# A change to a kernel

A Trainium2 kernel in raw Bass. Each change is traced through the code before it is run; then its result is given, and at the end why.

## The inputs

The reference program's inputs, by name, type and shape:

~~~text
x: float32 [4, 256, 256]
ctx_2048: float32 [4, 256, 256]
L0_ffn_gate_w: float32 [64, 256]
L0_ffn_e_bias: float32 [64]
L0_ffn_gate_proj: float32 [64, 176, 256]
L0_ffn_up_proj: float32 [64, 176, 256]
L0_ffn_down_proj: float32 [64, 256, 176]
L0_ffn_shared_gate_w: float32 [352, 256]
L0_ffn_shared_up_w: float32 [352, 256]
L0_ffn_shared_down_w: float32 [256, 352]
~~~

## The kernel

This version passes the check below. Parts that the changes do not touch are left out, as marked.

~~~python
import concourse.bass as bass
from concourse import mybir
from contextlib import ExitStack
def xattn_moe_kernel(
    nc: bass.Bass,
    x: bass.AP,
    ctx_kn: bass.AP,
    gate_kn: bass.AP,
    e_bias: bass.AP,
    w_gu: bass.AP,
    w_down: bass.AP,
    ws_gu: bass.AP,
# ... lines 13 to 16 left out
):
    fp32, bf16, fp16, i32 = mybir.dt.float32, mybir.dt.bfloat16, mybir.dt.float16, mybir.dt.int32
    ALU = mybir.AluOpType
    ACT = mybir.ActivationFunctionType
    X = mybir.AxisListType.X
    P = 128
    T, H = x.shape
    BATCH = ctx_kn.shape[0]
    E = gate_kn.shape[1]
    I = w_down.shape[1]
# ... lines 27 to 32 stand in the diff
    ROW = H + E
    LN_EPS, FP8_MAX, ACT_EPS, W_EPS, SCALE = 1e-5, 448.0, 1e-4, 1e-6, 2.5
    I0, I1 = 96, I - 96
    MAX_SLOTS = (T * TOPK + E * (P - 1)) // P
    R = 4
# ... lines 38 to 43 left out
    with ctx:
        def sb(name, shape, dt=fp32):
            return ctx.enter_context(nc.sbuf_tensor(name, shape, dt))
        def sem(name):
            return ctx.enter_context(nc.semaphore(name))
        ident = sb("ident", [P, P])
        ident_bf = sb("ident_bf", [P, P], bf16)
# ... lines 51 to 54 left out
        tie = sb("tie", [P, NGROUP, NGROUP])
# ... lines 56 to 59 left out
        x_sb = sb("x_sb", [P, C, H])
        c_sb = sb("c_sb", [P, BATCH * KB, H])
        gate_sb = sb("gate_sb", [P, KB, E])
        bias_sb = sb("bias_sb", [P, E])
# ... lines 64 to 66 left out
        stats = sb("stats", [P, C, 6])
        mv = sb("mv", [P, C, 2])
        var_e = sb("var_e", [P, C])
        std = sb("std", [P, C])
        rstd = sb("rstd", [P, C])
        nt = sb("nt", [P, C])
        early = sb("early", [P, 3 * C * H])
        ln = early[:, 0:C * H].rearrange("p (c h) -> p c h", c=C)
        qv = early[:, C * H:2 * C * H]
        qm = early[:, 2 * C * H:3 * C * H]
        xq = sb("xq", [P, C, H], bf16)
        cq = sb("cq", [P, BATCH * KB, H], bf16)
        amax = sb("amax", [P, C * KB])
        qs = sb("qs", [P, C * KB])
        dq = sb("dq", [P, C * KB])
        camax = sb("camax", [P, C * KB])
        cmx = sb("cmx", [16, 1])
        cdiag = sb("cdiag", [16, 16])
# ... lines 85 to 90 stand in the diff
        xfT = sb("xfT", [P, C, KB, P])
        scores = sb("scores", [P, C, E])
        choice = sb("choice", [P, C, E])
        gtop = sb("gtop", [P, C * NGROUP, 8])
        gsc = sb("gsc", [P, C, NGROUP])
        gcmp = sb("gcmp", [P, C, NGROUP, NGROUP])
        geq = sb("geq", [P, C, NGROUP, NGROUP])
        grank = sb("grank", [P, C * NGROUP])
        gmask = sb("gmask", [P, C * NGROUP])
        masked = sb("masked", [P, C, E])
        top8 = sb("top8", [P, C, 8])
        replaced = sb("replaced", [P, C, E])
        mask = sb("mask", [P, C, E])
        mask_bf = sb("mask_bf", [P, C, E], bf16)
# ... lines 105 to 107 left out
        cnt = sb("cnt", [E, 1])
        ntl = sb("ntl", [E, 1])
        ntl_bf = sb("ntl_bf", [E, P], bf16)
        base = sb("base", [P, E])
        cum_col = sb("cum_col", [E, 1])
        pos = sb("pos", [P, C, E])
        pos8 = sb("pos8", [P, C, 8])
        posj = sb("posj", [P, C, 8])
        posp = sb("posp", [P, C, 8])
# ... lines 117 to 123 stand in the diff
        padv = sb("padv", [P, COLS])
        idx_tab = sb("idx_tab", [P, COLS], i32)
        slot_tab = sb("slot_tab", [1, COLS + 1], i32)
        quads_f = sb("quads_f", [1, 2])
        s_silu = sb("s_silu", [P, 2, I])
        s_up = sb("s_up", [P, 2, I])
        s_int = sb("s_int", [P, 2, I])
        s_iT = sb("s_iT", [I0, 2, 2, P])
        s_out = sb("s_out", [P, 2, H])
        fin = sb("fin", [P, C, H])
        gu_ring = sb("gu_ring", [P, R, KB * GU])
        d0_ring = sb("d0_ring", [I0, R, H])
        d1_ring = sb("d1_ring", [I1, R, H])
        rows = sb("rows", [P, R, ROW])
        wcol = sb("wcol", [P, R])
        gidx = sb("gidx", [P, R], i32)
        sidx = sb("sidx", [P, R], i32)
        rT = sb("rT", [P, 2, KB, P])
        silu = sb("silu", [P, 2, I])
        inter = sb("inter", [P, 2, I])
        iT = sb("iT", [I0, 2, 2, P])
        y = sb("y", [P, R, H])
# ... lines 146 to 164 stand in the diff
        acc_in = [sem(f"acc_in{a}") for a in range(2)]
        pool_go = sem("pool_go")
        wcol_ok = sem("wcol_ok")
        gidx_ok, sidx_ok = sem("gidx_ok"), sem("sidx_ok")
        rT_ps, rT_ok, gu_ps, silu_ok, inter_ok, iT_ps, iT_ok, out_ps, y_ok = (
            sem(n) for n in ("rT_ps", "rT_ok", "gu_ps", "silu_ok", "inter_ok", "iT_ps", "iT_ok", "out_ps", "y_ok"))
        acc_ld = [sem(f"acc_ld{c}") for c in range(C)]
        y_sum, done = sem("y_sum"), sem("done")
        block = ctx.enter_context(nc.Block())
        def chunks(dram, cols=None):
            return dram[0:T, 0:(cols or dram.shape[1])].rearrange("(c p) h -> p c h", p=P)
        MADE = 17
        def expert_of(eng, slot):
            return eng.value_load(slot_tab[0:1, bass.ds(slot, 1)], min_val=0, max_val=E - 1)
        def load_gu(eng, e, r):
            eng.dma_start(gu_ring[:, r, :], w_gu[bass.ds(e, 1), :, :].rearrange("a p n -> (a p) n")).then_inc(gu_in[r], 16)
        def load_down(eng, e, r):
            eng.dma_start(d0_ring[:, r, :], w_down[bass.ds(e, 1), 0:I0, :].rearrange("a i h -> (a i) h")).then_inc(d_in[r], 16)
            eng.dma_start(d1_ring[:, r, :], w_down[bass.ds(e, 1), I0:I, :].rearrange("a i h -> (a i) h")).then_inc(d_in[r], 16)
# ... lines 184 to 190 stand in the diff
            pool.indirect_dma_start(
                out=rows[:, r, :], out_offset=None, in_=xfw,
                in_offset=bass.IndirectOffsetOnAxis(ap=gidx[:, r:r + 1], axis=0),
                bounds_check=T + P - 1, oob_is_err=True).then_inc(row_in[r], 16)
        def add_chunk(pool, c):
            pool.wait_ge(sh_outc, c + 1)
            pool.tensor_tensor(fin[:, c, :], s_out[:, c % 2, :], x1[:, c, :], ALU.add).then_inc(sh_fin, 1)
# ... lines 198 to 203 stand in the diff
                act.wait_ge(sh_fin, c - 1)
            act.activation(s_out[:, c % 2, :], OB[c % 2][:, 0:H], ACT.Copy).then_inc(sh_outc, 1)
        def copy_rows(v, e, r, b):
            v.tensor_copy(wcol[:, r:r + 1], rows[:, r, bass.ds(e + H, 1)]).then_inc(wcol_ok, 1)
            v.tensor_copy(rT[:, b, :, :], XT[b][:, 0:H].rearrange("p (k t) -> p k t", k=KB)).then_inc(rT_ok, 1)
        def combine(v, r, count):
            v.wait_ge(silu_ok, count)
            v.wait_ge(wcol_ok, count)
            v.scalar_tensor_tensor(inter[:, r % 2, :], silu[:, r % 2, :], wcol[:, r:r + 1],
                                   GB[r % 2][:, I:GU], ALU.mult, ALU.mult).then_inc(inter_ok, 1)
        def turn(pe, src, b, to):
            pe.transpose(to[0:I0, 0:P], src[:, b, 0:I0], ident[:, :])
# ... lines 216 to 222 stand in the diff
            sp.dma_start(sd0_sb[:, :, :], ws_down[:, 0:I0, :].rearrange("a i h -> i a h")).then_inc(ld_sh, 16)
            sp.dma_start(sd1_sb[:, :, :], ws_down[:, I0:I, :].rearrange("a i h -> i a h")).then_inc(ld_sh, 16)
            sp.wait_ge(made, MADE)
            sp.dma_start(xfw[T:T + P, :], zeros[:, :]).then_inc(rows_st, 16)
            sp.wait_ge(xf_ok, C)
            sp.dma_start(chunks(xfw, H), xf[:, :, :]).then_inc(rows_st, 16)
            sp.wait_ge(cw_ok, 1)
            sp.dma_start(xfw[0:T, H:ROW].rearrange("(c p) h -> p c h", p=P), cw[:, :, :]).then_inc(rows_st, 16)
            sp.wait_ge(tabs_ok, 1)
# ... lines 232 to 236 left out
            with sp.Fori(0, QUADS) as i:
                with sp.If(i < quads):
                    for r in range(R):
                        e = expert_of(sp, i * R + (r + R))
                        sp.wait_ge(gu_ps, i * R + (r + 1))
                        load_gu(sp, e, r)
                        sp.wait_ge(out_ps, i * R + (r + 1))
                        load_down(sp, e, r)
            for r in range(R):
                sp.wait_ge(gu_in[r], quads * 16 + 16)
                sp.wait_ge(d_in[r], quads * 32 + 32)
            for a in range(2):
                sp.wait_ge(acc_in[a], quads * (16 * R // 2) + 32)
            for c in range(C):
                sp.dma_start(y0[:, c, :], acc[0][c * P:(c + 1) * P, :]).then_inc(acc_ld[c], 16)
                sp.dma_start(y1[:, c, :], acc[1][c * P:(c + 1) * P, :]).then_inc(acc_ld[c], 16)
            for c in range(C):
                sp.wait_ge(y_sum, c + 1)
                sp.dma_start(out[c * P:(c + 1) * P, :], y0[:, c, :]).then_inc(done, 16)
            sp.wait_ge(done, 16 * C)
        @block.gpsimd
        def _(pool):
            steps = [0]
            def step(ins):
                steps[0] += 1
                ins.then_inc(made, 1)
            def cut(t, pattern, mult, op, fill):
                pool.affine_select(out=t, in_=t, compare_op=op, fill=fill, base=0, pattern=pattern,
                                   channel_multiplier=mult).then_inc(made, 1)
# ... lines 266 to 279 left out
            cut(tie[:, :, :], [[1, NGROUP], [-1, NGROUP]], 0, ALU.is_gt, 0.0)
            step(pool.iota(iota_row[:, :], pattern=[[1, COLS]], base=0, channel_multiplier=0,
                           allow_small_or_imprecise_dtypes=True))
            step(pool.iota(iota_k[:, :, :], pattern=[[1, COLS], [0, TOPK]], base=0, channel_multiplier=0,
                           allow_small_or_imprecise_dtypes=True))
            step(pool.iota(part_pad[:, :], pattern=[[0, 1]], base=T + 1, channel_multiplier=1,
                           allow_small_or_imprecise_dtypes=True))
            step(pool.iota(token1[:, :], pattern=[[P, C]], base=1, channel_multiplier=1,
                           allow_small_or_imprecise_dtypes=True))
            assert steps[0] == MADE
# ... lines 290 to 306 stand in the diff
                pool.wait_ge(gidx_ok, R + f + 1)
                gather(pool, f)
            quads = quads_of(pool)
            with pool.Fori(0, QUADS) as i:
                with pool.If(i < quads):
                    for r in range(R):
                        pool.wait_ge(rT_ok, i * R + (r + 3))
                        pool.wait_ge(gidx_ok, i * R + (r + AHEAD + 1))
                        gather(pool, (r + 2) % R)
# ... lines 316 to 319 left out
                        pool.indirect_dma_start(
                            out=acc[r % 2], out_offset=bass.IndirectOffsetOnAxis(ap=sidx[:, r:r + 1], axis=0),
                            in_=y[:, r, :], in_offset=None, bounds_check=T + P - 1, oob_is_err=True,
                            compute_op=ALU.add).then_inc(acc_in[r % 2], 16)
            for r in range(R):
                pool.wait_ge(row_in[r], quads * 16 + (32 if r < 2 else 16))
        @block.scalar
        def _(act):
# ... lines 328 to 362 stand in the diff
            quads = quads_of(act)
            with act.Fori(0, QUADS) as i:
                with act.If(i < quads):
                    for r in range(R):
# ... lines 367 to 369 left out
                        act.activation(silu[:, (r + 1) % 2, :], GB[(r + 1) % 2][:, 0:I], ACT.Silu).then_inc(silu_ok, 1)
        @block.vector
        def _(v):
            made_by = [0]
            def step(ins):
                made_by[0] += 1
# ... lines 376 to 505 stand in the diff
            step(v.tensor_scalar(ntl[:, :], cnt[:, :], ROUND, ROUND, ALU.add, ALU.subtract))
            settle()
            v.tensor_copy(ntl_bf[:, :], ntl[:, 0:1].to_broadcast([E, P])).then_inc(ntl_ok, 1)
            v.wait_ge(cum_ps, 1)
            step(v.tensor_scalar(base[:, :], bank[1][:, E:2 * E], float(P), 1.0, ALU.mult, ALU.add))
            step(v.tensor_copy(cum_col[:, :], bank[1][0:E, 2 * E:2 * E + 1]))
            step(v.tensor_scalar(quads_f[:, 0:1], bank[1][0:1, E - 1:E], 1.0 / R, (R - 1.0) / R - 0.375, ALU.mult, ALU.add))
            settle()
            step(v.tensor_tensor(pos[:, :, :], bank[0][:, :].rearrange("p (c e) -> p c e", c=C),
                                 base[:, :].unsqueeze(1).to_broadcast([P, C, E]), ALU.add))
            v.tensor_scalar(slot_ge[:, :], iota_row[0:E, :], cum_col[:, 0:1], None, ALU.is_ge).then_inc(ge_ok, 1)
# ... lines 517 to 531 left out
            for c in range(C):
                v.tensor_tensor(oh_s[:, c, :, :], posj_h[:, c, :].unsqueeze(1).to_broadcast([P, COLS, TOPK]),
                                iota_k[:, :, :], ALU.is_equal).then_inc(ohs_ok, 1)
                v.tensor_tensor(oh_p[:, c, :, :], posp_h[:, c, :].unsqueeze(1).to_broadcast([P, P, TOPK]),
                                iota_k[:, 0:P, :], ALU.is_equal).then_inc(ohp_ok, 1)
# ... lines 537 to 546 left out
            v.tensor_tensor(cw[:, :, :], cw[:, :, :], winv[:, :].unsqueeze(2).to_broadcast([P, C, E]), ALU.mult).then_inc(cw_ok, 1)
            v.wait_ge(slot_ps, 1)
            step(v.tensor_scalar(slot_tab[:, 0:COLS], bank[1][0:1, 256:256 + COLS], E - 1.0, None, ALU.min))
            step(v.tensor_scalar(slot_tab[:, COLS:COLS + 1], quads_f[:, 0:1], ROUND, ROUND, ALU.add, ALU.subtract))
            v.wait_ge(tab_ps, 1)
            step(v.tensor_scalar(padv[:, :], bank[0][:, 0:COLS], 0.0, part_pad[:, 0:1], ALU.is_equal, ALU.mult))
            settle()
            v.scalar_tensor_tensor(idx_tab[:, :], bank[0][:, 0:COLS], -1.0, padv[:, :], ALU.add, ALU.add).then_inc(tabs_ok, 1)
            v.wait_ge(tabs_ok, 1)
# ... lines 556 to 561 stand in the diff
                v.tensor_copy(gidx[:, f:f + 1], idx_tab[:, R + f:R + f + 1]).then_inc(gidx_ok, 1)
            combine(v, 0, 1)
            with v.Fori(0, QUADS) as i:
                with v.If(i < quads):
                    for r in range(R):
# ... lines 567 to 571 left out
                        v.tensor_copy(gidx[:, g:g + 1], idx_tab[:, bass.ds(i * R + (r + AHEAD), 1)]).then_inc(gidx_ok, 1)
# ... lines 573 to 575 left out
                        v.tensor_copy(y[:, r, :], OB[r % 2][:, 0:H]).then_inc(y_ok, 1)
            for c in range(C):
                v.wait_ge(acc_ld[c], 32)
                v.tensor_tensor(y0[:, c, :], y0[:, c, :], y1[:, c, :], ALU.add).then_inc(y_sum, 1)
        @block.tensor
        def _(pe):
            pe.wait_ge(made, MADE)
            pe.wait_ge(camax_ok, 1)
# ... lines 584 to 622 stand in the diff
                ins.then_inc(sh_gu, 1)
            def shared_down(u):
                c, h = u // 2, u % 2
                pe.wait_ge(sh_iTc, u + 1)
                if h == 0 and c >= 2:
                    pe.wait_ge(sh_outc, c - 1)
                pe.matmul(OB[c % 2][:, 0:H], s_iT[0:I0, u % 2, 0, :], sd0_sb[:, h, :], start=(h == 0), stop=False)
                ins = pe.matmul(OB[c % 2][:, 0:H], s_iT[0:I1, u % 2, 1, :], sd1_sb[:, h, :], start=False, stop=(h == 1))
                if h == 1:
                    ins.then_inc(sh_out, 1)
            def shared_unit(u):
                if u + 1 < 2 * C:
                    shared_gu(u + 1)
                if u >= 1:
                    shared_down(u - 1)
# ... lines 638 to 644 stand in the diff
                                  start=(d == 0), stop=(d == c))
                for c in range(C):
                    ins = pe.matmul(bank[1][0:E, 0:1], mask_bf[:, c, :], ones_bf[:, 0:1], start=(c == 0), stop=(c == C - 1))
                ins.then_inc(cnt_ps, 1)
            def cumulate():
                pe.wait_ge(ntl_ok, 1)
                pe.matmul(bank[1][:, 0:2 * E], ntl_bf[:, :], trie_bf[:, :, :].rearrange("p a e -> p (a e)"), start=True, stop=True)
                pe.matmul(bank[1][0:E, 2 * E:2 * E + 1], trie_bf[:, 0, :], ntl_bf[:, 0:1], start=True, stop=True).then_inc(cum_ps, 1)
            def slot_experts():
                pe.wait_ge(ge_ok, 1)
                pe.matmul(bank[1][0:1, 256:256 + COLS], ones_f[0:E, 0:1], slot_ge[:, :], start=True, stop=True).then_inc(slot_ps, 1)
            def places():
                for n in range(C * 8):
                    c = n // 8
                    if n % 8 == 0:
                        pe.wait_ge(ohj_ok, c + 1)
                        pe.wait_ge(ohp_ok, c + 1)
# ... lines 662 to 668 stand in the diff
                shared_unit(u)
                if u in between:
                    between[u]()
            shared_down(2 * C - 1)
            def turn_rows(r, b):
                for k in range(KB):
                    ins = pe.transpose(XT[b][:, k * P:(k + 1) * P], rows[:, r, k * P:(k + 1) * P], ident[:, :])
                ins.then_inc(rT_ps, 1)
            def gate_up(r, b):
                for k in range(KB):
                    ins = pe.matmul(GB[b][:, 0:GU], rT[:, b, k, :], gu_ring[:, r, k * GU:(k + 1) * GU],
                                    start=(k == 0), stop=(k == KB - 1))
                ins.then_inc(gu_ps, 1)
# ... lines 682 to 689 left out
            with pe.Fori(0, QUADS) as i:
                with pe.If(i < quads):
                    for r in range(R):
# ... lines 693 to 703 left out
                        pe.matmul(OB[b][:, 0:H], iT[0:I1, b, 1, :], d1_ring[:, r, :], start=False, stop=True).then_inc(out_ps, 1)
def kernel(x, ctx_2048, L0_ffn_gate_w, L0_ffn_e_bias, L0_ffn_gate_proj, L0_ffn_up_proj, L0_ffn_down_proj,
# ... lines 706 to 735 left out
    ins = [nc.dram_tensor(k, v.shape, mybir.dt.from_np(v.dtype), kind="ExternalInput").ap() for k, v in host.items()]
# ... lines 737 to 742 left out
~~~

## The check

Each version is built for the chip and then run in the instruction-level simulator with its race detector on. The run must end, and the outputs must be finite and agree with the reference within bounds. A version can fail by a data race, a semaphore race, a deadlock, NaN or inf, wrong values, a read of memory that it has not written, or a refusal by the build. The simulator fills memory that was never written with NaN and refuses most reads of bytes that still belong to an earlier tile. The race detector takes semaphore waits and drains, with what follows from them, as order. Queue order serves between TensorE's matmuls and transposes, except in the row-tile case below; on another engine it does not order a compute instruction's write after an earlier compute instruction's read, whatever the distance. It also counts as data races, when nothing orders them, two engines on one PSUM bank and 32-partition quadrant, reads included; two matmuls from different row tiles of one tiling mode into one bank and quadrant; and two Pool instructions in which different Q7 cores both read or both write the same 16 partitions, the cores being counted from each operand's start partition. A wait on an engine's compute instruction covers its earlier compute instructions. Most reads of SBUF or PSUM bytes last written under another tensor's name are refused, padding included.

## Change 1, to the kernel above

~~~diff
--- before.py
+++ after.py
@@ -27,6 +27,7 @@
     GU = 2 * I
     C = T // P
     CPB = C // BATCH
+    HC = C // 2
     KB = H // P
     TOPK, NGROUP, TOPG = 8, 8, 4
     GSZ = E // NGROUP
@@ -85,6 +86,10 @@
         cqs = sb("cqs", [P, C * KB])
         cdq = sb("cdq", [P, C * KB])
         dqq = sb("dqq", [P, C, KB, KB])
+        early_c = sb("early_c", [P, 2 * C * H])
+        cv = early_c[:, 0:C * H]
+        cm = early_c[:, C * H:2 * C * H]
+        att = sb("att", [P, 2, H])
         xqT = sb("xqT", [P, C, KB, P], bf16)
         x1 = sb("x1", [P, C, H])
         xf = sb("xf", [P, C, H])
@@ -117,7 +122,7 @@
         posj_h = sb("posj_h", [P, C, 8], fp16)
         posp_h = sb("posp_h", [P, C, 8], fp16)
         iota_k = sb("iota_k", [P, COLS, TOPK], fp16)
-        oh_p = sb("oh_p", [P, C, P, TOPK], fp16)
+        oh_p = early_c[:, 0:C * P * TOPK // 2].bitcast(fp16).rearrange("p (c q k) -> p c q k", c=C, k=TOPK)
         oh_s = early[:, 0:C * 8 * COLS // 2].bitcast(fp16).rearrange("p (c j k) -> p c j k", c=C, k=TOPK)
         oh_j = sb("oh_j", [P, C, COLS, TOPK], fp16)
         slot_ge = sb("slot_ge", [E, COLS])
@@ -146,19 +151,22 @@
         y0, y1 = x_sb, c_sb
         bank = [ctx.enter_context(nc.psum_tensor(f"bank{b}", [P, 512], fp32)) for b in range(8)]
         XT, GB, IT, OB = bank[0:2], bank[2:4], bank[4:6], bank[6:8]
-        ld_x, ld_c, ld_gate, ld_bias, ld_sh = (sem(n) for n in ("ld_x", "ld_c", "ld_gate", "ld_bias", "ld_sh"))
+        ld_x = [sem(f"ld_x{h}") for h in range(2)]
+        ld_c, ld_gate, ld_bias, ld_sh = (sem(n) for n in ("ld_c", "ld_gate", "ld_bias", "ld_sh"))
+        cqs_ok, dqq_ok = sem("cqs_ok"), sem("dqq_ok")
         made = sem("made")
         dve = sem("dve")
         ln_var, ln_std = sem("ln_var"), sem("ln_std")
-        camax_ok, camaxT_ok, cmx_ok, cbc_ok = (sem(n) for n in ("camax_ok", "camaxT_ok", "cmx_ok", "cbc_ok"))
+        camax_ok, camaxT_ok, cmx_v, cmx_ok, cbc_ok = (sem(n) for n in ("camax_ok", "camaxT_ok", "cmx_v", "cmx_ok", "cbc_ok"))
+        cv_ok, cm_ok, cq_ok, t_ok, tx_ok = (sem(n) for n in ("cv_ok", "cm_ok", "cq_ok", "t_ok", "tx_ok"))
         xq_ok, xqT_ps, xqT_ok, att_ps, att_used = (sem(n) for n in ("xq_ok", "xqT_ps", "xqT_ok", "att_ps", "att_used"))
         xf_ok, xfT_ps, xfT_ok, logit_ps, score_ok = (sem(n) for n in ("xf_ok", "xfT_ps", "xfT_ok", "logit_ps", "score_ok"))
         mask_ok, cnt_ps, ntl_ok, cum_ps = (sem(n) for n in ("mask_ok", "cnt_ps", "ntl_ok", "cum_ps"))
         ohs_ok, ohj_ok, ohp_ok = (sem(n) for n in ("ohs_ok", "ohj_ok", "ohp_ok"))
         tab_ps, ge_ok, slot_ps, tabs_ok = (sem(n) for n in ("tab_ps", "ge_ok", "slot_ps", "tabs_ok"))
         rows_st, cw_ok, zero_ok = sem("rows_st"), sem("cw_ok"), sem("zero_ok")
-        sh_gu, sh_act, sh_int, sh_iT, sh_iTc, sh_out, sh_outc, sh_fin = (
-            sem(n) for n in ("sh_gu", "sh_act", "sh_int", "sh_iT", "sh_iTc", "sh_out", "sh_outc", "sh_fin"))
+        sh_gu, sh_act, sh_up, sh_int, sh_iT, sh_iTc, sh_out, sh_outc, sh_fin = (
+            sem(n) for n in ("sh_gu", "sh_act", "sh_up", "sh_int", "sh_iT", "sh_iTc", "sh_out", "sh_outc", "sh_fin"))
         row_in = [sem(f"row_in{r}") for r in range(R)]
         gu_in = [sem(f"gu_in{r}") for r in range(R)]
         d_in = [sem(f"d_in{r}") for r in range(R)]
@@ -184,7 +192,7 @@
         def quads_of(eng):
             return eng.value_load(slot_tab[0:1, COLS:COLS + 1], min_val=1, max_val=QUADS)
         ONE_HOTS_AT = {8: [0, 1, 2], 9: [3, 4, 5], 10: [6, 7]}
-        FIRST_ROWS_AT = 12
+        VECTOR_FROM = 12
         def gather(pool, r):
             pool.wait_ge(rows_st, 48)
             pool.sem_inc(pool_go, 1)
@@ -198,6 +206,9 @@
         def copy_iT(eng, to, b):
             eng.activation(to[0:I0, b, 0, :], IT[b][0:I0, 0:P], ACT.Copy)
             return eng.activation(to[0:I1, b, 1, :], IT[b][0:I1, P:2 * P], ACT.Copy)
+        def vector_out(v, c):
+            v.wait_ge(sh_out, c + 1)
+            v.tensor_tensor(fin[:, c, :], OB[c % 2][:, 0:H], x1[:, c, :], ALU.add).then_inc(sh_fin, 1)
         def shared_out(act, c):
             act.wait_ge(sh_out, c + 1)
             if c >= 2:
@@ -216,7 +227,9 @@
             return pe.transpose(to[0:I1, P:2 * P], src[:, b, I0:I], ident[:, :])
         @block.sync
         def _(sp):
-            sp.dma_start(x_sb[:, :, :], chunks(x)).then_inc(ld_x, 16)
+            for h in range(2):
+                sp.dma_start(x_sb[:, h * HC:(h + 1) * HC, :],
+                             x[h * HC * P:(h + 1) * HC * P, :].rearrange("(c p) n -> p c n", p=P)).then_inc(ld_x[h], 16)
             sp.dma_start(gate_sb[:, :, :], gate_kn.rearrange("(k p) e -> p k e", p=P)).then_inc(ld_gate, 16)
             sp.dma_start(bias_sb[:, :], e_bias.partition_broadcast(P)).then_inc(ld_bias, 16)
             sp.dma_start(sgu_sb[:, :, :], ws_gu.rearrange("a p n -> p a n")).then_inc(ld_sh, 16)
@@ -290,17 +303,25 @@
             for a in range(2):
                 pool.dma_start(acc[a][T:T + P, :], zeros[:, 0:H]).then_inc(acc_in[a], 16)
             pool.dma_start(chunks(acc[1]), zeros[:, 0:H].unsqueeze(1).to_broadcast([P, C, H])).then_inc(acc_in[1], 16)
-            for u in range(2 * C):
-                pool.wait_ge(sh_act, 2 * (u + 1))
+            pool.wait_ge(cv_ok, C * KB)
+            pool.wait_ge(cm_ok, 1)
+            pool.tensor_tensor(cv[:, :], cv[:, :], cm[:, :], ALU.add).then_inc(cq_ok, 1)
+            pool.wait_ge(cq_ok, 1)
+            pool.tensor_tensor(cq[:, :, :].rearrange("p a n -> p (a n)"), cv[:, :], cm[:, :], ALU.subtract).then_inc(cq_ok, 1)
+            for c in range(C):
+                pool.wait_ge(t_ok, KB * (c + 1))
+                pool.tensor_tensor(att[:, c % 2, :], att[:, c % 2, :], x_sb[:, c, :], ALU.add).then_inc(tx_ok, 1)
+            for u in range(VECTOR_FROM):
+                pool.wait_ge(sh_act, u + 1)
+                pool.wait_ge(sh_up, u + 1)
                 pool.tensor_tensor(s_int[:, u % 2, :], s_silu[:, u % 2, :], s_up[:, u % 2, :], ALU.mult).then_inc(sh_int, 1)
                 if u % 2 == 0 and u >= 4:
                     add_chunk(pool, u // 2 - 2)
-                if u == FIRST_ROWS_AT:
-                    for r in range(R):
-                        pool.wait_ge(gidx_ok, r + 1)
-                        gather(pool, r)
-            add_chunk(pool, C - 2)
-            add_chunk(pool, C - 1)
+            add_chunk(pool, VECTOR_FROM // 2 - 2)
+            for r in range(R):
+                pool.wait_ge(gidx_ok, r + 1)
+                gather(pool, r)
+            add_chunk(pool, VECTOR_FROM // 2 - 1)
             pool.wait_ge(sh_fin, C)
             pool.dma_start(chunks(acc[0]), fin[:, :, :]).then_inc(acc_in[0], 16)
             for f in range(2):
@@ -328,35 +349,51 @@
             act.dma_start(c_sb[:, :, :], ctx_kn.rearrange("b (k p) n -> p (b k) n", p=P)).then_inc(ld_c, 16)
             act.wait_ge(ln_var, 1)
             act.activation(std[:, :], var_e[:, :], ACT.Sqrt).then_inc(ln_std, 1)
-            for b in range(2):
-                act.wait_ge(xqT_ps, b + 1)
-                act.activation(xqT[:, 4 * b:4 * b + 4, :, :], bank[2 + b][:, :].bitcast(bf16).rearrange(
-                    "p (c k t) -> p c k t", c=4, k=KB), ACT.Copy).then_inc(xqT_ok, 1)
-            act.wait_ge(ln_var, 2)
-            act.activation(std[:, :], var_e[:, :], ACT.Sqrt).then_inc(ln_std, 1)
-            for b in range(C // 2):
-                act.wait_ge(xfT_ps, b + 1)
-                act.activation(xfT[:, 2 * b:2 * b + 2, :, :], bank[b][:, :].rearrange(
-                    "p (c k t) -> p c k t", c=2, k=KB), ACT.Copy).then_inc(xfT_ok, 1)
-            act.wait_ge(logit_ps, 1)
-            act.activation(scores[:, :, :], bank[4][:, :].rearrange("p (c e) -> p c e", c=C), ACT.Sigmoid).then_inc(score_ok, 1)
+            act.wait_ge(cqs_ok, 1)
+            act.wait_ge(ld_c, 16)
+            for s in range(C * KB):
+                a, n = s // KB, s % KB
+                act.activation(cv[:, s * P:(s + 1) * P], c_sb[:, a, n * P:(n + 1) * P], ACT.Copy,
+                               scale=cqs[:, s:s + 1]).then_inc(cv_ok, 1)
+            act.wait_ge(dqq_ok, 1)
+            for h in range(2):
+                act.wait_ge(xqT_ps, h + 1)
+                act.activation(xqT[:, h * HC:(h + 1) * HC, :, :], bank[2 + h][:, :].bitcast(bf16).rearrange(
+                    "p (c k t) -> p c k t", c=HC, k=KB), ACT.Copy).then_inc(xqT_ok, 1)
+                for c in range(h * HC, (h + 1) * HC):
+                    act.wait_ge(att_ps, 2 * c + 1)
+                    if c >= 2:
+                        act.wait_ge(att_used, c - 1)
+                    for n in range(KB):
+                        act.activation(att[:, c % 2, n * P:(n + 1) * P], bank[4 + c % 2][:, n * P:(n + 1) * P], ACT.Copy,
+                                       scale=dqq[:, c, 0, n:n + 1]).then_inc(t_ok, 1)
+            for h in range(2):
+                act.wait_ge(ln_var, 2 + h)
+                act.activation(std[:, h * HC:(h + 1) * HC], var_e[:, h * HC:(h + 1) * HC], ACT.Sqrt).then_inc(ln_std, 1)
+            for h in range(2):
+                for b in range(h * HC // 2, (h + 1) * HC // 2):
+                    act.wait_ge(xfT_ps, b + 1)
+                    act.activation(xfT[:, 2 * b:2 * b + 2, :, :], bank[b][:, :].rearrange(
+                        "p (c k t) -> p c k t", c=2, k=KB), ACT.Copy).then_inc(xfT_ok, 1)
+                act.wait_ge(logit_ps, h + 1)
+                act.activation(scores[:, h * HC:(h + 1) * HC, :], bank[4 + h][:, 0:HC * E].rearrange(
+                    "p (c e) -> p c e", c=HC), ACT.Sigmoid).then_inc(score_ok, 1)
             for u in range(2 * C):
                 act.wait_ge(sh_gu, u + 1)
                 if u >= 2:
                     act.wait_ge(sh_int, u - 1)
                 act.activation(s_silu[:, u % 2, :], GB[u % 2][:, 0:I], ACT.Silu).then_inc(sh_act, 1)
-                act.activation(s_up[:, u % 2, :], GB[u % 2][:, I:GU], ACT.Copy).then_inc(sh_act, 1)
+                if u < VECTOR_FROM:
+                    act.activation(s_up[:, u % 2, :], GB[u % 2][:, I:GU], ACT.Copy).then_inc(sh_up, 1)
                 act.wait_ge(sh_iT, u + 1)
                 copy_iT(act, s_iT, u % 2).then_inc(sh_iTc, 1)
-                if u % 2 == 0 and u >= 4:
+                if u % 2 == 0 and 4 <= u < VECTOR_FROM + 2:
                     shared_out(act, u // 2 - 2)
                 if u in ONE_HOTS_AT:
                     for c in ONE_HOTS_AT[u]:
                         act.wait_ge(ohs_ok, c + 1)
                         act.activation(oh_j[:, c, :, :], oh_s[:, c, :, :], ACT.Copy,
                                        scale=token1[:, c:c + 1]).then_inc(ohj_ok, 1)
-            shared_out(act, C - 2)
-            shared_out(act, C - 1)
             act.wait_ge(gu_ps, 1)
             act.activation(silu[:, 0, :], GB[0][:, 0:I], ACT.Silu).then_inc(silu_ok, 1)
             act.wait_ge(tabs_ok, 1)
@@ -376,130 +413,156 @@
                 ins.then_inc(dve, 1)
             def settle():
                 v.wait_ge(dve, made_by[0])
-            def norm_stats(src, n):
-                for c in range(C):
+            def norm_stats(src, c0, c1):
+                for c in range(c0, c1):
                     step(v.bn_stats(stats[:, c, :], src[:, c, :]))
                 settle()
-                for c in range(C):
+                for c in range(c0, c1):
                     step(v.bn_aggr(mv[:, c, :], stats[:, c, :]))
                 settle()
-                v.tensor_scalar(var_e[:, :], mv[:, :, 1], LN_EPS, None, ALU.add).then_inc(ln_var, 1)
+                v.tensor_scalar(var_e[:, c0:c1], mv[:, c0:c1, 1], LN_EPS, None, ALU.add).then_inc(ln_var, 1)
+            def norm_rstd(c0, c1, n):
+                cs = slice(c0, c1)
                 v.wait_ge(ln_var, n)
                 v.wait_ge(ln_std, n)
-                step(v.reciprocal(rstd[:, :], std[:, :]))
-                settle()
-                step(v.tensor_tensor(nt[:, :], rstd[:, :], rstd[:, :], ALU.mult))
-                settle()
-                step(v.tensor_tensor(nt[:, :], nt[:, :], var_e[:, :], ALU.mult))
-                settle()
-                step(v.tensor_scalar(nt[:, :], nt[:, :], -0.5, 1.5, ALU.mult, ALU.add))
-                settle()
-                step(v.tensor_tensor(rstd[:, :], rstd[:, :], nt[:, :], ALU.mult))
+                step(v.reciprocal(rstd[:, cs], std[:, cs]))
+                settle()
+                step(v.tensor_tensor(nt[:, cs], rstd[:, cs], rstd[:, cs], ALU.mult))
+                settle()
+                step(v.scalar_tensor_tensor(nt[:, cs], nt[:, cs], -0.5, var_e[:, cs], ALU.mult, ALU.mult))
+                settle()
+                step(v.scalar_tensor_tensor(rstd[:, cs], nt[:, cs], 1.5, rstd[:, cs], ALU.add, ALU.mult))
                 settle()
             def normalise(dst, src, c):
                 return v.tensor_scalar(dst[:, c, :], src[:, c, :], mv[:, c, 0:1], rstd[:, c:c + 1],
                                        ALU.subtract, ALU.mult)
-            def quantise(dst, src, scale):
-                seg = "p (s n) -> p s n"
-                step(v.tensor_tensor(qv[:, :].rearrange(seg, n=P), src, scale.unsqueeze(2).to_broadcast([P, C * KB, P]), ALU.mult))
-                settle()
-                step(v.tensor_scalar(qm[:, :].bitcast(i32), qv[:, :].bitcast(i32), 0x7F800000, None, ALU.bitwise_and))
-                settle()
-                step(v.tensor_scalar(qm[:, :], qm[:, :], 2.0 ** -6, 1.5 * 2.0 ** 20, ALU.max, ALU.mult))
-                settle()
-                step(v.tensor_tensor(qv[:, :], qv[:, :], qm[:, :], ALU.add))
-                settle()
-                return v.tensor_tensor(dst, qv[:, :].rearrange(seg, n=P), qm[:, :].rearrange(seg, n=P), ALU.subtract)
-            def scales(src, floor, mul, div):
+            def magnitude(to, of):
+                step(v.tensor_scalar(to.bitcast(i32), of.bitcast(i32), 0x7F800000, None, ALU.bitwise_and))
+                settle()
+                return v.tensor_scalar(to, to, 2.0 ** -6, 1.5 * 2.0 ** 20, ALU.max, ALU.mult)
+            def scales(src, floor, mul, div, to):
                 step(v.tensor_scalar(div[:, :], src, floor, None, ALU.max))
                 settle()
                 step(v.reciprocal(mul[:, :], div[:, :]))
                 settle()
-                step(v.tensor_scalar(mul[:, :], mul[:, :], FP8_MAX, None, ALU.mult))
-                step(v.tensor_scalar(div[:, :], div[:, :], 1.0 / FP8_MAX, None, ALU.mult))
-                settle()
+                v.tensor_scalar(mul[:, :], mul[:, :], FP8_MAX, None, ALU.mult).then_inc(to, 1)
+                v.tensor_scalar(div[:, :], div[:, :], 1.0 / FP8_MAX, None, ALU.mult).then_inc(to, 1)
+            for h in range(2):
+                v.wait_ge(ld_x[h], 16)
+                for c in range(h * HC, (h + 1) * HC):
+                    step(v.bn_stats(stats[:, c, :], x_sb[:, c, :]))
+            settle()
+            for c in range(C):
+                step(v.bn_aggr(mv[:, c, :], stats[:, c, :]))
+            settle()
+            v.tensor_scalar(var_e[:, :], mv[:, :, 1], LN_EPS, None, ALU.add).then_inc(ln_var, 1)
             v.wait_ge(ld_c, 16)
             v.tensor_reduce(camax[:, :], c_sb[:, :, :].rearrange("p a (n m) -> p (a n) m", m=P), X, ALU.max,
                             apply_absolute_value=True).then_inc(camax_ok, 1)
+            norm_rstd(0, C, 1)
+            for c in range(HC):
+                step(normalise(ln, x_sb, c))
             v.wait_ge(camaxT_ok, 1)
-            step(v.tensor_reduce(cmx[:, :], bank[0][0:16, 0:P], X, ALU.max))
-            settle()
+            v.tensor_reduce(cmx[:, :], bank[0][0:16, 0:P], X, ALU.max).then_inc(cmx_v, 1)
+            v.wait_ge(cmx_v, 1)
             v.tensor_scalar(cdiag[:, :], ident[0:16, 0:16], cmx[:, 0:1], None, ALU.mult).then_inc(cmx_ok, 1)
+            for c in range(HC, C):
+                step(normalise(ln, x_sb, c))
             v.wait_ge(cbc_ok, 1)
-            scales(bank[1][:, 0:C * KB], W_EPS, cqs, cdq)
-            step(quantise(cq[:, :, :].rearrange("p a (n m) -> p (a n) m", m=P),
-                          c_sb[:, :, :].rearrange("p a (n m) -> p (a n) m", m=P), cqs[:, :]))
-            v.wait_ge(ld_x, 16)
-            norm_stats(x_sb, 1)
-            for c in range(C):
-                step(normalise(ln, x_sb, c))
-            settle()
-            step(v.tensor_reduce(amax[:, :], ln[:, :, :].rearrange("p c (k m) -> p (c k) m", m=P), X, ALU.max,
-                                 apply_absolute_value=True))
-            settle()
-            scales(amax[:, :], ACT_EPS, qs, dq)
-            quantise(xq[:, :, :].rearrange("p c (k m) -> p (c k) m", m=P),
-                     ln[:, :, :].rearrange("p c (k m) -> p (c k) m", m=P), qs[:, :]).then_inc(xq_ok, 1)
+            scales(bank[1][:, 0:C * KB], W_EPS, cqs, cdq, cqs_ok)
+            ln_seg = ln.rearrange("p c (k m) -> p (c k) m", m=P)
+            step(v.tensor_reduce(amax[:, :], ln_seg, X, ALU.max, apply_absolute_value=True))
+            settle()
+            scales(amax[:, :], ACT_EPS, qs, dq, dve)
+            made_by[0] += 2
+            settle()
+            for h in range(2):
+                ss, es = slice(h * C, (h + 1) * C), slice(h * HC * H, (h + 1) * HC * H)
+                step(v.tensor_tensor(qv[:, es].rearrange("p (s n) -> p s n", n=P), ln_seg[:, ss, :],
+                                     qs[:, ss].unsqueeze(2).to_broadcast([P, C, P]), ALU.mult))
+                settle()
+                step(magnitude(qm[:, es], qv[:, es]))
+                settle()
+                step(v.tensor_tensor(qv[:, es], qv[:, es], qm[:, es], ALU.add))
+                settle()
+                v.tensor_tensor(xq[:, h * HC:(h + 1) * HC, :].rearrange("p c n -> p (c n)"), qv[:, es], qm[:, es],
+                                ALU.subtract).then_inc(xq_ok, 1)
+                if h == 0:
+                    v.wait_ge(cv_ok, C * KB)
+                    magnitude(cm[:, :], cv[:, :]).then_inc(cm_ok, 1)
+            v.wait_ge(cqs_ok, 2)
             for h in range(CPB):
-                step(v.tensor_tensor(
+                v.tensor_tensor(
                     dqq[:, h::CPB, :, :], dq[:, :].rearrange("p (c k) -> p c k", k=KB)[:, h::CPB, :].unsqueeze(3)
-                    .to_broadcast([P, BATCH, KB, KB]), cdq[:, :].rearrange("p (b k n) -> p b k n", b=BATCH, k=KB), ALU.mult))
-            settle()
-            for c in range(C):
-                v.wait_ge(att_ps, c + 1)
-                ps = bank[4 + c % 4][:, :].rearrange("p (k n) -> p k n", k=KB)
-                for k in range(KB):
-                    for n in range(KB):
-                        cols = slice(n * P, (n + 1) * P)
-                        ins = v.scalar_tensor_tensor(x1[:, c, cols], ps[:, k, cols], dqq[:, c, k, n:n + 1],
-                                                     (x_sb if k == 0 else x1)[:, c, cols], ALU.mult, ALU.add)
-                        if (k, n) == (KB - 1, KB - 1):
-                            ins.then_inc(att_used, 1)
-                        else:
-                            step(ins)
-                    if k == 0:
-                        settle()
+                    .to_broadcast([P, BATCH, KB, KB]), cdq[:, :].rearrange("p (b k n) -> p b k n", b=BATCH, k=KB),
+                    ALU.mult).then_inc(dqq_ok, 1)
+            v.wait_ge(dqq_ok, CPB)
+            def attend(c):
+                v.wait_ge(att_ps, 2 * c + 2)
+                v.wait_ge(tx_ok, c + 1)
+                for n in range(KB):
+                    cols = slice(n * P, (n + 1) * P)
+                    ins = v.scalar_tensor_tensor(x1[:, c, cols], bank[6 + c % 2][:, cols], dqq[:, c, 1, n:n + 1],
+                                                 att[:, c % 2, cols], ALU.mult, ALU.add)
+                    if n == KB - 1:
+                        ins.then_inc(att_used, 1)
+                    else:
+                        step(ins)
+            for c in range(HC):
+                attend(c)
+            v.wait_ge(att_used, HC)
+            settle()
+            norm_stats(x1, 0, HC)
+            attend(HC)
+            norm_rstd(0, HC, 2)
+            for c in range(HC):
+                normalise(xf, x1, c).then_inc(xf_ok, 1)
+            for c in range(HC + 1, C):
+                attend(c)
             v.wait_ge(att_used, C)
             settle()
-            norm_stats(x1, 2)
-            for c in range(C):
+            norm_stats(x1, HC, C)
+            norm_rstd(HC, C, 3)
+            for c in range(HC, C):
                 normalise(xf, x1, c).then_inc(xf_ok, 1)
-            v.wait_ge(score_ok, 1)
             v.wait_ge(ld_bias, 16)
-            step(v.tensor_tensor(choice[:, :, :], scores[:, :, :], bias_sb[:, :].unsqueeze(1).to_broadcast([P, C, E]), ALU.add))
-            settle()
-            for c in range(C):
-                for g in range(NGROUP):
-                    step(v.max(gtop[:, c * NGROUP + g, :], choice[:, c, g * GSZ:(g + 1) * GSZ]))
-            settle()
-            step(v.tensor_tensor(gsc[:, :, :].rearrange("p c g -> p (c g)"), gtop[:, :, 0], gtop[:, :, 1], ALU.add))
-            settle()
-            shape = [P, C, NGROUP, NGROUP]
-            other, own = gsc[:, :, :].unsqueeze(2).to_broadcast(shape), gsc[:, :, :].unsqueeze(3).to_broadcast(shape)
-            step(v.tensor_tensor(gcmp[:, :, :, :], other, own, ALU.is_gt))
-            step(v.tensor_tensor(geq[:, :, :, :], other, own, ALU.is_equal))
-            settle()
-            step(v.tensor_tensor(geq[:, :, :, :], geq[:, :, :, :], tie[:, :, :].unsqueeze(1).to_broadcast(shape), ALU.mult))
-            settle()
-            step(v.tensor_tensor(gcmp[:, :, :, :], gcmp[:, :, :, :], geq[:, :, :, :], ALU.add))
-            settle()
-            step(v.tensor_reduce(grank[:, :], gcmp[:, :, :, :].rearrange("p c g o -> p (c g) o"), X, ALU.add))
-            settle()
-            step(v.tensor_scalar(gmask[:, :], grank[:, :], float(TOPG), None, ALU.is_lt))
-            settle()
-            step(v.tensor_tensor(masked[:, :, :].rearrange("p c (g s) -> p (c g) s", s=GSZ),
-                                 choice[:, :, :].rearrange("p c (g s) -> p (c g) s", s=GSZ),
-                                 gmask[:, :].unsqueeze(2).to_broadcast([P, C * NGROUP, GSZ]), ALU.mult))
-            settle()
-            for c in range(C):
-                step(v.max(top8[:, c, :], masked[:, c, :]))
-            settle()
-            for c in range(C):
-                step(v.match_replace(replaced[:, c, :], top8[:, c, :], masked[:, c, :], -3.0e38))
-            settle()
-            v.tensor_tensor(mask_bf[:, :, :], replaced[:, :, :], masked[:, :, :], ALU.not_equal).then_inc(mask_ok, 1)
-            step(v.tensor_tensor(mask[:, :, :], replaced[:, :, :], masked[:, :, :], ALU.not_equal))
-            settle()
+            for h in range(2):
+                cs, gs = slice(h * HC, (h + 1) * HC), slice(h * HC * NGROUP, (h + 1) * HC * NGROUP)
+                v.wait_ge(score_ok, h + 1)
+                step(v.tensor_tensor(choice[:, cs, :], scores[:, cs, :], bias_sb[:, :].unsqueeze(1).to_broadcast([P, HC, E]), ALU.add))
+                settle()
+                for c in range(h * HC, (h + 1) * HC):
+                    for g in range(NGROUP):
+                        step(v.max(gtop[:, c * NGROUP + g, :], choice[:, c, g * GSZ:(g + 1) * GSZ]))
+                settle()
+                step(v.tensor_tensor(gsc[:, cs, :].rearrange("p c g -> p (c g)"), gtop[:, gs, 0], gtop[:, gs, 1], ALU.add))
+                settle()
+                shape = [P, HC, NGROUP, NGROUP]
+                other, own = gsc[:, cs, :].unsqueeze(2).to_broadcast(shape), gsc[:, cs, :].unsqueeze(3).to_broadcast(shape)
+                step(v.tensor_tensor(gcmp[:, cs, :, :], other, own, ALU.is_gt))
+                step(v.tensor_tensor(geq[:, cs, :, :], other, own, ALU.is_equal))
+                settle()
+                step(v.tensor_tensor(geq[:, cs, :, :], geq[:, cs, :, :], tie[:, :, :].unsqueeze(1).to_broadcast(shape), ALU.mult))
+                settle()
+                step(v.tensor_tensor(gcmp[:, cs, :, :], gcmp[:, cs, :, :], geq[:, cs, :, :], ALU.add))
+                settle()
+                step(v.tensor_reduce(grank[:, gs], gcmp[:, cs, :, :].rearrange("p c g o -> p (c g) o"), X, ALU.add))
+                settle()
+                step(v.tensor_scalar(gmask[:, gs], grank[:, gs], float(TOPG), None, ALU.is_lt))
+                settle()
+                step(v.tensor_tensor(masked[:, cs, :].rearrange("p c (g s) -> p (c g) s", s=GSZ),
+                                     choice[:, cs, :].rearrange("p c (g s) -> p (c g) s", s=GSZ),
+                                     gmask[:, gs].unsqueeze(2).to_broadcast([P, HC * NGROUP, GSZ]), ALU.mult))
+                settle()
+                for c in range(h * HC, (h + 1) * HC):
+                    step(v.max(top8[:, c, :], masked[:, c, :]))
+                settle()
+                for c in range(h * HC, (h + 1) * HC):
+                    step(v.match_replace(replaced[:, c, :], top8[:, c, :], masked[:, c, :], -3.0e38))
+                settle()
+                v.tensor_tensor(mask_bf[:, cs, :], replaced[:, cs, :], masked[:, cs, :], ALU.not_equal).then_inc(mask_ok, 1)
+                step(v.tensor_tensor(mask[:, cs, :], replaced[:, cs, :], masked[:, cs, :], ALU.not_equal))
+                settle()
             v.wait_ge(cnt_ps, 1)
             step(v.tensor_scalar(cnt[:, :], bank[1][0:E, 0:1], 1.0 / P, (P - 1.0) / P - HALF, ALU.mult, ALU.add))
             settle()
@@ -556,6 +619,12 @@
             for r in range(R):
                 v.tensor_copy(gidx[:, r:r + 1], idx_tab[:, r:r + 1]).then_inc(gidx_ok, 1)
             quads = quads_of(v)
+            for u in range(VECTOR_FROM, 2 * C):
+                v.wait_ge(sh_act, u + 1)
+                v.tensor_tensor(s_int[:, u % 2, :], s_silu[:, u % 2, :], GB[u % 2][:, I:GU], ALU.mult).then_inc(sh_int, 1)
+                if u % 2 == 0 and u > VECTOR_FROM:
+                    vector_out(v, u // 2 - 1)
+            vector_out(v, C - 1)
             for f in range(2):
                 v.wait_ge(rT_ps, f + 1)
                 copy_rows(v, expert_of(v, f), f, f)
@@ -584,39 +653,49 @@
             pe.transpose(bank[0][0:16, 0:P], camax[:, :], ident[:, :]).then_inc(camaxT_ok, 1)
             pe.wait_ge(cmx_ok, 1)
             pe.matmul(bank[1][:, 0:16], ones_f[0:16, :], cdiag[:, :], start=True, stop=True).then_inc(cbc_ok, 1)
-            pe.wait_ge(xq_ok, 1)
+            pe.wait_ge(cq_ok, 2)
+            for h in range(2):
+                pe.wait_ge(xq_ok, h + 1)
+                to = bank[2 + h][:, :].bitcast(bf16).rearrange("p (c k t) -> p c k t", c=HC, k=KB)
+                for c in range(HC):
+                    for k in range(KB):
+                        ins = pe.transpose(to[:, c, k, :], xq[:, h * HC + c, k * P:(k + 1) * P], ident_bf[:, :])
+                ins.then_inc(xqT_ps, 1)
             for c in range(C):
-                to = bank[2 + c // 4][:, :].bitcast(bf16).rearrange("p (c k t) -> p c k t", c=4, k=KB)
+                pe.wait_ge(xqT_ok, c // HC + 1)
+                if c >= 2:
+                    pe.wait_ge(att_used, c - 1)
                 for k in range(KB):
-                    ins = pe.transpose(to[:, c % 4, k, :], xq[:, c, k * P:(k + 1) * P], ident_bf[:, :])
-                if c % 4 == 3:
-                    ins.then_inc(xqT_ps, 1)
-            for c in range(C):
-                pe.wait_ge(xqT_ok, c // 4 + 1)
-                if c >= 4:
-                    pe.wait_ge(att_used, c - 3)
-                for k in range(KB):
-                    ins = pe.matmul(bank[4 + c % 4][:, k * H:(k + 1) * H], xqT[:, c, k, :],
-                                    cq[:, (c // CPB) * KB + k, :], start=True, stop=True)
-                ins.then_inc(att_ps, 1)
-            for c in range(C):
-                pe.wait_ge(xf_ok, c + 1)
-                for k in range(KB):
-                    at = ((c % 2) * KB + k) * P
-                    ins = pe.transpose(bank[c // 2][:, at:at + P], xf[:, c, k * P:(k + 1) * P], ident[:, :])
-                if c % 2:
-                    ins.then_inc(xfT_ps, 1)
-            pe.wait_ge(ld_gate, 16)
-            for c in range(C):
-                pe.wait_ge(xfT_ok, c // 2 + 1)
-                for k in range(KB):
-                    ins = pe.matmul(bank[4][:, c * E:(c + 1) * E], xfT[:, c, k, :], gate_sb[:, k, :],
-                                    start=(k == 0), stop=(k == KB - 1))
-            ins.then_inc(logit_ps, 1)
+                    pe.matmul(bank[4 + 2 * k + c % 2][:, 0:H], xqT[:, c, k, :],
+                              cq[:, (c // CPB) * KB + k, :], start=True, stop=True).then_inc(att_ps, 1)
+            def turn_normalised(h):
+                for c in range(h * HC, (h + 1) * HC):
+                    pe.wait_ge(xf_ok, c + 1)
+                    for k in range(KB):
+                        at = ((c % 2) * KB + k) * P
+                        ins = pe.transpose(bank[c // 2][:, at:at + P], xf[:, c, k * P:(k + 1) * P], ident[:, :])
+                    if c % 2:
+                        ins.then_inc(xfT_ps, 1)
+            def logits(h):
+                pe.wait_ge(ld_gate, 16)
+                for c in range(h * HC, (h + 1) * HC):
+                    pe.wait_ge(xfT_ok, c // 2 + 1)
+                    at = (c - h * HC) * E
+                    for k in range(KB):
+                        ins = pe.matmul(bank[4 + h][:, at:at + E], xfT[:, c, k, :], gate_sb[:, k, :],
+                                        start=(k == 0), stop=(k == KB - 1))
+                ins.then_inc(logit_ps, 1)
+            for h in range(2):
+                turn_normalised(h)
+                logits(h)
             def shared_gu(u):
                 c, h = u // 2, u % 2
                 if u >= 2:
-                    pe.wait_ge(sh_act, 2 * (u - 1))
+                    if u - 2 < VECTOR_FROM:
+                        pe.wait_ge(sh_up, u - 1)
+                        pe.wait_ge(sh_act, u - 1)
+                    else:
+                        pe.wait_ge(sh_int, u - 1)
                 for k in range(KB):
                     ins = pe.matmul(GB[u % 2][:, 0:GU], xfT[:, c, k, :], sgu_sb[:, h, k * GU:(k + 1) * GU],
                                     start=(k == 0), stop=(k == KB - 1))
@@ -638,7 +717,7 @@
                 pe.wait_ge(sh_int, u + 1)
                 turn(pe, s_int, u % 2, IT[u % 2]).then_inc(sh_iT, 1)
             def counts():
-                pe.wait_ge(mask_ok, 1)
+                pe.wait_ge(mask_ok, 2)
                 for c in range(C):
                     for d in range(c + 1):
                         pe.matmul(bank[0][:, c * E:(c + 1) * E], (tri_bf if d == c else ones_bf)[:, :], mask_bf[:, d, :],
@@ -662,7 +741,6 @@
                     ins = pe.matmul(bank[0][:, 0:COLS], oh_p[:, c, :, n % 8], oh_j[:, c, :, n % 8], start=(n == 0), stop=(n == C * 8 - 1))
                 ins.then_inc(tab_ps, 1)
             pe.wait_ge(ld_sh, 48)
-            pe.wait_ge(score_ok, 1)
             shared_gu(0)
             between = {4: counts, 5: cumulate, 6: slot_experts, 11: places}
             for u in range(2 * C):
~~~

### Trace

1. Hunks in order.
 - `HC = C // 2`.
 - `early_c` holds `cv` and `cm`, `att` has two slots, and `oh_p` moves onto `early_c`.
 - `ld_x` becomes two semaphores. New ones are `cqs_ok`, `dqq_ok`, `cmx_v`, `cv_ok`, `cm_ok`, `cq_ok`, `t_ok`, `tx_ok`, `sh_up`.
 - `VECTOR_FROM = 12`, `vector_out`, and the x load in halves.
 - Pool: context rounding, `att` plus `x_sb`, 12 shared products, and first gathers after that loop.
 - ACT: `cv` scaling, first attention block scaled from bank 4/5, halved sqrt, copies and sigmoid, shortened `shared_out` range.
 - DVE: split norms, halved `xq`, `dqq` under `dqq_ok`, `attend`, halved routing, products from unit 12.
 - PE: attention k in bank 4+2k+c%2, halved logits in banks 4 and 5, new `shared_gu` waits, `mask_ok` 2, `score_ok` wait removed.

2. Constants. Old `bank[2 + b]` as bf16 holds 1024 columns = 4·KB·128, so KB = 2 and H = 256. Two such banks serve all chunks, so C = 8 and HC = 4. `cdq` has C·KB = 16 columns viewed as (b k n) against [P, BATCH, KB, KB], so BATCH·4 = 16, BATCH = 4, CPB = 2.

3. Does `oh_p` fit, and who last used its bytes? C·P·TOPK//2 = 4096 fp32 words, and `early_c` has 2·8·256 = 4096. Pool's last read of `cv`/`cm` increments `cq_ok` to 2. PE waits `cq_ok` 2 before the attention matmuls, and DVE waits `att_ps` in `attend`, long before the one-hots. The view keeps the one tensor name. That reuse is ordered.

4. Context path. ACT waits `cqs_ok` 1: `scales` increments once for `mul` (cqs) and then for `div` (cdq). ACT reads only `cqs`, so 1 is right there. DVE waits `cqs_ok` 2 before `cdq`. Sixteen `cv_ok` increments precede `magnitude(cm, cv)`; `cm_ok` precedes Pool's add, which waits on its own `cq_ok` 1 before subtracting. Ordered.

5. Is x complete at every reader? `x[h*HC*P:...]` is 512 rows per half, one semaphore each. DVE waits both. Pool reads `x_sb` after `t_ok`, which follows ACT's `xqT_ps`, PE's `xq_ok`, and so DVE's waits. Complete.

6. `dqq`. DVE runs `for h in range(CPB)`, writing `dqq[:, h::CPB, :, :]` with `.then_inc(dqq_ok, 1)`. Instruction h=0 writes chunks 0, 2, 4, 6; instruction h=1 writes chunks 1, 3, 5, 7. DVE itself does `v.wait_ge(dqq_ok, CPB)`, that is 2. ACT does `act.wait_ge(dqq_ok, 1)` and then reads `scale=dqq[:, c, 0, n:n + 1]`. What orders ACT's c=1 read after the second write?
 - c=0: reads chunk 0, from the first write, which value 1 covers.
 - c=1: waits `att_ps` 3 and, as c < 2, no `att_used`. PE's matmuls for c=1 waited `cq_ok` 2, `xq_ok` 2 and `xqT_ok` 1. The last `xq_ok` increment precedes both `dqq` writes on DVE. No DVE event later than the first `dqq` write stands behind `att_ps` 3.
 - c=2: waits `att_used` 1, from `attend(0)`, which follows `wait_ge(dqq_ok, 2)`; ordered from there through c=7.
 So ACT's two c=1 reads and DVE's h=1 write of `dqq[:, 1, 0, :]` have nothing between them. The overview page of the Trainium skill says engines run in parallel and synchronise only through semaphores. The value 1 is a completion of the first instruction only. This is an unordered write and read of SBUF.

7. Attention banks. At c≥2, PE rewrites bank 4+c%2 after `att_used` c-1. `attend(c-2)` waited `tx_ok` c-1, behind Pool's `t_ok` 2(c-1), so ACT's reads are over. Bank 6+c%2 is read by DVE, covered by `att_used`. `att[c%2]` is rewritten by ACT after the same value. For c=7 the value is 6 = chunk 5 done. These hold.

8. Norm and routing. `norm_rstd` gives (rstd²·(-0.5)·var + 1.5)·rstd, the same Newton step, with a settle between steps. `ln_std` 2 and 3 match the two ACT sqrts. Logits half 0 go to bank 4 after `xfT_ok` 1, which follows all ACT attention reads; half 1 goes to bank 5. Four chunks of 64 columns fit. `counts` waits `mask_ok` 2, matching one increment per half.

9. Does removing `pe.wait_ge(score_ok, 1)` expose bank 4? `turn(0)` into IT[0] = bank 4 waits `sh_int` 1, which follows ACT's first silu, queued after both sigmoids. `shared_gu(0)` uses bank 2, whose xfT copy was covered by `xfT_ok` 3 in `logits(1)`. Closed by those two waits.

10. Shared tail. ACT calls `shared_out(act, u // 2 - 2)` when `u % 2 == 0 and 4 <= u < VECTOR_FROM + 2`, that is u < 14: u = 4, 6, 8, 10, 12, giving c = 0, 1, 2, 3, 4. The two calls after the loop are removed. DVE does `vector_out(v, u // 2 - 1)` only at u = 14, c = 6, then c = 7. Who evacuates chunk 5? Each `shared_out` increments `sh_outc` once, so it stops at 5, and `vector_out` does not touch it.
 - Pool: `add_chunk(pool, VECTOR_FROM // 2 - 1)` is chunk 5 and waits `sh_outc` 6.
 - PE: `shared_down(14)`, c=7 and h=0, waits `sh_outc` 6.
 Neither wait is ever met; PE stops before unit 14's down projection and Pool before its last dense chunk. This is a second fault, a hang, on any schedule.

11. Handover of products. ACT at u=12 waits `sh_int` 11, then `sh_iT` 12 has passed before it, so Pool's 12 increments precede DVE's first. DVE reads `GB[u % 2][:, I:GU]` after `sh_act` u+1, so it does not meet ACT's silu in that bank. `shared_gu(14)` waits `sh_int` 13, after that read. Clean.

12. Weighing. Two faults stand. The `dqq` pair has no ordering on any schedule, so the race detector should see it whatever the timing, and it falls in the attention phase at chunk 1. The `sh_outc` hang is also certain, but lies at shared unit 14, much later. The race is met first; if races were reported only after a finished run, the hang would show instead. The forecast is a data race on `dqq` between VectorE's second write and ScalarE's chunk 1 scale read.

Verdict before the run: it fails with a data race (chance of passing: 2 in 100).

### Result

The version failed with a data race.

~~~text
RaceCondition: Single-core race (core 0)
READ(dqq) without proper synchronization with prior op WRITE(dqq) which is DVE instruction #55, but this READ is only synchronized with DVE instructions through #54.
Prior Instruction I-968 : DVE TensorTensor out=[dt.float32@dqq_set+4:[[32, 128], [8, 4], [1, 4]]] in=[dt.float32@dq_set+2:[[16, 128], [4, 4], [1, 2], [0, 2]], dt.float32@cdq_set:[[16, 128], [1, 16]]] op=AluOpType.mult  update:S[dqq_ok]++1
Current Instruction I-647 : ACT Activation wait:S[att_ps]>=3 out=[dt.float32@att_set+256:[[512, 128], [1, 128]]] in=[dt.float32@bank5_set:[[512, 128], [1, 128]], 0, dt.float32@dqq_set+4:[[32, 128], [1, 1]], 0] func=ActivationFunctionType.Copy  update:S[t_ok]++1
~~~

## Trying a fix

Step 6: ScalarE's I-647, chunk 1, waits only `att_ps` 3 and is covered through DVE #54; #55 writes its `dqq` words. Waiting `CPB` covers both. Step 10's missing chunk 5 is mended too, as is an `ln_std`/`att_used` cycle.

~~~diff
--- before.py
+++ after.py
@@ -356,5 +356,5 @@
                 act.activation(cv[:, s * P:(s + 1) * P], c_sb[:, a, n * P:(n + 1) * P], ACT.Copy,
                                scale=cqs[:, s:s + 1]).then_inc(cv_ok, 1)
-            act.wait_ge(dqq_ok, 1)
+            act.wait_ge(dqq_ok, CPB)
             for h in range(2):
                 act.wait_ge(xqT_ps, h + 1)
@@ -388,5 +388,5 @@
                 act.wait_ge(sh_iT, u + 1)
                 copy_iT(act, s_iT, u % 2).then_inc(sh_iTc, 1)
-                if u % 2 == 0 and 4 <= u < VECTOR_FROM + 2:
+                if u % 2 == 0 and 4 <= u < VECTOR_FROM + 4:
                     shared_out(act, u // 2 - 2)
                 if u in ONE_HOTS_AT:
@@ -515,8 +515,9 @@
             norm_stats(x1, 0, HC)
             attend(HC)
+            attend(HC + 1)
             norm_rstd(0, HC, 2)
             for c in range(HC):
                 normalise(xf, x1, c).then_inc(xf_ok, 1)
-            for c in range(HC + 1, C):
+            for c in range(HC + 2, C):
                 attend(c)
             v.wait_ge(att_used, C)
~~~

Both `dqq` writes now precede every ScalarE read. `u` = 14 evacuates chunk 5, so `sh_outc` reaches 6. ScalarE's chunk 7 needs `att_used` 6, yet `norm_rstd(0, HC, 2)` held VectorE at 5, waiting for a square root queued behind chunk 7; `attend(HC + 1)` first breaks that cycle. No space is added. `sh_fin` 4 still counts Pool's first four adds. Left-out lines and unseen later faults remain the risk; passing is likelier than not. Chance of passing: 83 in 100.

The patched version passed the check.

The passing run bears out the four edits together; the patched version was not run on a chip. The patch cures the race. It gives up ScalarE's start on the attention copies beside the second `dqq` product, and moves VectorE's first-half `norm_rstd` behind one more `attend`. No run tested the `VECTOR_FROM + 4` hunk or the `attend(HC + 1)` move alone, so neither hang was seen, and that both hunks are needed rests on the code, not on a run.

## Why change 1 failed

The deciding rule is in the code: a count reached by the first of two increments does not cover the second. Before the change VectorE read `dqq` itself, after a `settle()` behind both products, so no other engine needed the count. The overview page of the Trainium skill calls unsynchronised concurrent access a real hazard, so a chip could scale chunk 1 by stale values. How often is not run.

The trace in hindsight. Step 6 decided it, and the message confirms it.

Step 7 is false in "These hold." ScalarE's c = 7 reads wait for `att_used` 6, which needs `attend(5)`. That stands behind `norm_rstd(0, HC, 2)`, which waits for `ln_std` 2, and ScalarE issues that root only after c = 7: a deadlock by the code, though no run showed it. The patched version moves `attend(HC + 1)` ahead of `norm_rstd`.

Step 12's "Two faults stand" is therefore false: three do, and without the race the run would stop at c = 7, before unit 14.

Step 10's missing chunk 5 recounts right, but was not run alone. The patched version's `VECTOR_FROM + 4` adds u = 14.

To carry over. When a tensor is filled by several writes that share one semaphore, check for each read that its waits, with what follows from them, cover the write holding its bytes. When an engine waits for something that a partner issues only after a loop, check that the loop can end without work that the waiting engine does only after that wait.
